# A change to a kernel

A Trainium2 kernel in Tile for eight cores. Each change is traced through the code before it is run; then its result is given, and at the end why.

## The inputs

From the reference program:

~~~python
kernel_name = 'mk_prb_d1_jaxref_r8_678f8f'
_drawn_inputs = setup_float32
def setup_float32(seed: int=0):
    np.random.seed(seed)
    _w = jnp.asarray
    def _L0_attn_setup():
        import jax, jax.numpy as jnp
        import numpy as np
        B, T, H = (4, 512, 256)
        G_EPS = 0.5
        LN_EPS = 1e-05
        INIT_STD = 0.02
        def _g_log(x):
            return jnp.where(x >= 0, jnp.log(jax.nn.relu(x) + G_EPS), -jax.nn.softplus(-x))
        key = jax.random.key(0)
        ks = jax.random.split(key, 4)
        return {'hidden_states': jax.random.normal(ks[0], (B, T, H), jnp.float32), 'W_z': jax.random.normal(ks[1], (H, H), jnp.float32) * INIT_STD, 'b_z': jnp.zeros((H,), jnp.float32), 'W_h': jax.random.normal(ks[2], (H, H), jnp.float32) * INIT_STD, 'b_h': jnp.zeros((H,), jnp.float32), 'ln_w': jnp.ones((H,), jnp.float32), 'ln_b': jnp.zeros((H,), jnp.float32), 'h0': jax.random.normal(ks[3], (H,), jnp.float32) * INIT_STD}
    _L0_attn_in = _L0_attn_setup()
    def _L0_ffn_setup():
        import jax, jax.numpy as jnp
        import numpy as np
        NUM_EXPERTS = 8
        TOP_K = 2
        HIDDEN = 256
        FFN = 704
        BATCH, SEQ = (2, 128)
        key = jax.random.key(0)
        ks = jax.random.split(key, 5)
        scale = 0.02
        hidden_states = jax.random.normal(ks[0], (BATCH, SEQ, HIDDEN), dtype=jnp.float32)
        w_gate = jax.random.normal(ks[1], (NUM_EXPERTS, HIDDEN), dtype=jnp.float32) * scale
        w1 = jax.random.normal(ks[2], (NUM_EXPERTS, FFN, HIDDEN), dtype=jnp.float32) * scale
        w2 = jax.random.normal(ks[3], (NUM_EXPERTS, HIDDEN, FFN), dtype=jnp.float32) * scale
        w3 = jax.random.normal(ks[4], (NUM_EXPERTS, FFN, HIDDEN), dtype=jnp.float32) * scale
        return {'hidden_states': hidden_states, 'w_gate': w_gate, 'w1': w1, 'w2': w2, 'w3': w3}
    _L0_ffn_in = _L0_ffn_setup()
    _d = {'L0_attn_hidden_states': _L0_attn_in['hidden_states'], 'L0_attn_W_z': _L0_attn_in['W_z'], 'L0_attn_b_z': _L0_attn_in['b_z'], 'L0_attn_W_h': _L0_attn_in['W_h'], 'L0_attn_b_h': _L0_attn_in['b_h'], 'L0_attn_ln_w': _L0_attn_in['ln_w'], 'L0_attn_ln_b': _L0_attn_in['ln_b'], 'L0_attn_h0': _L0_attn_in['h0'], 'L0_ffn_w_gate': _L0_ffn_in['w_gate'], 'L0_ffn_w1': _L0_ffn_in['w1'], 'L0_ffn_w2': _L0_ffn_in['w2'], 'L0_ffn_w3': _L0_ffn_in['w3']}
    _x0 = _d['L0_attn_hidden_states']
    _d['L0_attn_hidden_states'] = jax.random.normal(jax.random.fold_in(jax.random.key(0), 1), (2, 1024, 256), dtype=_x0.dtype)
    del _x0
    return _d
def setup_float32(seed=0):
    import zlib
    import numpy as np
    out = dict(_drawn_inputs(seed))
    spreads = {'L0_attn_b_z': (0.0, 1.18),
     'L0_attn_b_h': (0.0, 0.939),
     'L0_attn_ln_w': (1.0, 0.2),
     'L0_attn_ln_b': (0.0, 0.389)}
    factors = {'L0_attn_h0': 64.0,
     'L0_ffn_w_gate': 6.286,
     'L0_ffn_w1': 5.52,
     'L0_ffn_w2': 5.451,
     'L0_ffn_w3': 5.452,
     'L0_attn_W_h': 6.592}
    for name, (base, spread) in spreads.items():
        noise = np.random.default_rng([zlib.crc32(name.encode()), seed]).standard_normal(out[name].shape)
        drawn = base * np.exp(spread * noise) if base else spread * noise
        out[name] = jnp.asarray(drawn.astype(out[name].dtype))
    for name, factor in factors.items():
        out[name] = (out[name] * factor).astype(out[name].dtype)
    return out
def setup_inputs():
    return {k: jnp.asarray(v).astype(jnp.bfloat16) for k, v in setup_float32(0).items()}
~~~

## The kernel

This version passes the check below.

~~~python
import numpy as np
import concourse.bass as bass
from concourse import mybir
from contextlib import ExitStack
G = [list(range(8))]
C = 96
NTOT = 2 * 1025 * 256
BF = mybir.dt.bfloat16
F32 = mybir.dt.float32
U32 = mybir.dt.uint32
A = mybir.AluOpType
AF = mybir.ActivationFunctionType
AX = mybir.AxisListType
ET = mybir.EngineType
LNEXP = "natural_log_exp_and_others"
SILU = "silu_and_others"
def input_shard_spec():
    return {"L0_attn_hidden_states": (("core_a",), ("core_b", "hbm"), None)}
def kernel(tc, ins, outs):
    nc = tc.nc
    V, S, PE, GP, SY = nc.vector, nc.scalar, nc.tensor, nc.gpsimd, nc.sync
    x = ins["L0_attn_hidden_states"]
    out = outs[0]
    with ExitStack() as ctx:
        wk = ctx.enter_context(tc.sbuf_pool(name="wk", bufs=1))
        gp = ctx.enter_context(tc.sbuf_pool(name="gp", bufs=4))
        ps_l = ctx.enter_context(tc.psum_pool(name="ps_l", bufs=1))
        ps_b = ctx.enter_context(tc.psum_pool(name="ps_b", bufs=7))
        ctx.enter_context(tc.manual_schedule())
        def T(shape, dt, name):
            return wk.tile(shape, dt, name=name)
        def pb(shape, dt=F32):
            return ps_b.tile(shape, dt, name="pb")
        xt = T([128, 2, 256], BF, "xt")
        S.dma_start(out=xt[:], in_=x[0].rearrange("(n p) d -> p n d", p=128))
        S.preload_act_table_set(LNEXP)
        pid = SY.partition_id()
        w1, w2, w3 = ins["L0_ffn_w1"], ins["L0_ffn_w2"], ins["L0_ffn_w3"]
        mine = lambda w: w[bass.ds(pid, 1), :, :].rearrange("a r c -> (a r) c")
        wa = T([128, 2, 2, 704], BF, "wa")
        wb = T([128, 6, 256], BF, "wb")
        SY.dma_start_transpose(out=wa[:, :, 0, :], in_=mine(w3))
        SY.dma_start_transpose(out=wa[:, :, 1, :], in_=mine(w1))
        SY.dma_start_transpose(out=wb[:, 0:5, :], in_=mine(w2)[:, 0:640])
        w2r = T([128, 2, 64], BF, "w2r")
        SY.dma_start(out=w2r[:], in_=mine(w2)[:, 640:704].rearrange("(h p) f -> p h f", p=128))
        wg = T([128, 256], BF, "wg")
        brow = T([128, 2, 256], BF, "brow")
        epsc = T([128, 1], F32, "epsc")
        onesb = T([128, 256], BF, "onesb")
        V.memset(onesb[:], 1.0)
        V.memset(wg[:], 0.0)
        V.memset(brow[:], 0.0)
        V.memset(epsc[:], 1e-5)
        S.dma_start(out=wg[0:8, :], in_=ins["L0_ffn_w_gate"][:, :])
        wz = T([128, 2, 256], BF, "wz")
        wh = T([128, 2, 256], BF, "wh")
        S.dma_start(out=wz[:], in_=ins["L0_attn_W_z"][:, :].rearrange("(h p) d -> p h d", p=128))
        S.dma_start(out=brow[0:1, 0, :], in_=ins["L0_attn_b_z"][:].unsqueeze(0))
        S.dma_start(out=wh[:], in_=ins["L0_attn_W_h"][:, :].rearrange("(h p) d -> p h d", p=128))
        S.dma_start(out=brow[0:1, 1, :], in_=ins["L0_attn_b_h"][:].unsqueeze(0))
        h0 = T([128, 2], BF, "h0")
        SY.dma_start(out=h0[:], in_=ins["L0_attn_h0"][:].rearrange("(h p) -> p h", p=128))
        tab = np.full((8, 9), -1e30, np.float32)
        tab[:, 8] = 0.0
        for r in range(8):
            for q in range(8):
                if q // 4 == r // 4 and q < r:
                    tab[r, q] = 0.0
        table = nc.inline_tensor(tab, name="carry_mask")
        cmask = T([128, 9], F32, "cmask")
        SY.dma_start(out=cmask[:], in_=table[bass.ds(pid, 1), :].to_broadcast([128, 9]))
        lnw = T([128, 256], BF, "lnw")
        lnb = T([128, 256], BF, "lnb")
        SY.dma_start(out=lnw[:], in_=ins["L0_attn_ln_w"][:].unsqueeze(0).to_broadcast([128, 256]))
        SY.dma_start(out=lnb[:], in_=ins["L0_attn_ln_b"][:].unsqueeze(0).to_broadcast([128, 256]))
        onesf = T([128, 256], F32, "onesf")
        onesn = T([128, 128], F32, "onesn")
        ident = T([128, 128], BF, "ident")
        identf = T([128, 128], F32, "identf")
        triSf = T([128, 128], F32, "triSf")
        triS = T([128, 128], BF, "triS")
        iot = T([128, C, 8], BF, "iot")
        iota8 = T([128, 8], F32, "iota8")
        GP.affine_select(out=ident[:], in_=onesb[:, 0:128], pattern=[[-1, 128]], compare_op=A.is_equal, fill=0.0, base=0, channel_multiplier=1)
        GP.affine_select(out=triS[:], in_=onesb[:, 0:128], pattern=[[1, 128]], compare_op=A.is_gt, fill=0.0, base=0, channel_multiplier=-1)
        GP.iota(out=iota8[:], pattern=[[1, 8]], base=0, channel_multiplier=0, allow_small_or_imprecise_dtypes=True)
        GP.iota(out=iot[:], pattern=[[1, C], [0, 8]], base=1, channel_multiplier=0, allow_small_or_imprecise_dtypes=True)
        GP.memset(onesf[:], 1.0)
        GP.affine_select(out=triSf[:], in_=onesf[:, 0:128], pattern=[[1, 128]], compare_op=A.is_gt, fill=0.0, base=0, channel_multiplier=-1)
        GP.tensor_copy(identf[:], ident[:])
        GP.memset(onesn[:], 1.0 / NTOT)
        gt = T([128, 6, 2, 3, 128], BF, "gt")
        GP.memset(gt[0:64, 5], 0.0)
        GP.memset(wb[0:64, 5, :], 0.0)
        def warm(k):
            p = pb([128, 256])
            for _ in range(k):
                PE.matmul(p[:], lhsT=onesb[:, 0:128], rhs=onesb[:], start=True, stop=True)
        warm(10)
        st = T([128, 2, 6], F32, "st")
        mv = T([128, 2, 2], F32, "mv")
        for n in range(2):
            V.bn_stats(out=st[:, n, :], in_=xt[:, n, :])
        for n in range(2):
            V.bn_aggr(out=mv[:, n, :], in_=st[:, n, :])
        rstd = T([128, 2], F32, "rstd")
        pxT = pb([128, 2, 256], BF)
        for n in range(2):
            for dk in range(2):
                PE.transpose(pxT[:, dk, n * 128 : (n + 1) * 128], xt[:, n, dk * 128 : (dk + 1) * 128], ident[:])
        xT = T([128, 2, 256], BF, "xT")
        S.copy(xT[:], pxT[:])
        S.activation(rstd[:], mv[:, :, 1], AF.Ln, bias=epsc[:])
        S.activation(rstd[:], rstd[:], AF.Exp, scale=-0.5)
        pg_ = pb([128, 2, 128], BF)
        for dk in range(2):
            PE.transpose(pg_[:, dk, :], wg[:, dk * 128 : (dk + 1) * 128], ident[:])
        warm(2)
        wgT = T([128, 2, 8], BF, "wgT")
        V.tensor_copy(wgT[:], pg_[:, :, 0:8])
        lg = pb([128, 3, 8])
        for dk in range(2):
            PE.matmul(lg[:, 2, :], lhsT=onesb[:, 0:128], rhs=wgT[:, dk, :], start=dk == 0, stop=dk == 1)
        for n in range(2):
            for dk in range(2):
                PE.matmul(lg[:, n, :], lhsT=xT[:, dk, n * 128 : (n + 1) * 128], rhs=wgT[:, dk, :], start=dk == 0, stop=dk == 1)
        gs = T([128, 8], F32, "gs")
        xn = T([128, 2, 256], BF, "xn")
        V.tensor_copy(gs[:], lg[:, 2, :])
        for n in range(2):
            V.tensor_scalar(out=xn[:, n, :], in0=xt[:, n, :], scalar1=mv[:, n, 0:1], scalar2=rstd[:, n : n + 1], op0=A.subtract, op1=A.mult)
        def transpose4(src, name):
            p = pb([128, 2, 256], BF)
            for h in range(2):
                for dk in range(2):
                    PE.transpose(p[:, dk, h * 128 : (h + 1) * 128], src[:, h, dk * 128 : (dk + 1) * 128], ident[:])
            t = T([128, 2, 256], BF, name)
            S.copy(t[:], p[:])
            return t
        wzT = transpose4(wz, "wzT")
        warm(1)
        kz = pb([128, 2, 256])
        kh = pb([128, 2, 256])
        pxt = pb([128, 2, 256], BF)
        for n in range(2):
            for dk in range(2):
                PE.transpose(pxt[:, dk, n * 128 : (n + 1) * 128], xn[:, n, dk * 128 : (dk + 1) * 128], ident[:])
        xnT = T([128, 2, 256], BF, "xnT")
        S.copy(xnT[:], pxt[:])
        whT = transpose4(wh, "whT")
        lo_ = T([128, 2, 8], F32, "logits")
        t8 = T([128, 2, 8], F32, "t8")
        ix = T([128, 2, 8], U32, "ix")
        ixf = T([128, 2, 2], F32, "ixf")
        m0 = T([128, 2, 8], F32, "m0")
        m1 = T([128, 2, 8], F32, "m1")
        mask = T([128, 2, 8], BF, "mask")
        dl = T([128, 2, 8], F32, "dl")
        for n in range(2):
            V.scalar_tensor_tensor(out=lo_[:, n, :], in0=gs[:], scalar=mv[:, n, 0:1], in1=lg[:, n, :], op0=A.mult, op1=A.subtract, reverse1=True)
        for n in range(2):
            V.max(out=t8[:, n, :], in_=lo_[:, n, :])
        for n in range(2):
            V.max_index(out=ix[:, n, :], in_max=t8[:, n, :], in_values=lo_[:, n, :])
        V.tensor_copy(ixf[:], ix[:, :, 0:2])
        i8b = iota8[:].unsqueeze(1).to_broadcast([128, 2, 8])
        V.tensor_tensor(out=m0[:], in0=i8b, in1=ixf[:, :, 0:1].to_broadcast([128, 2, 8]), op=A.is_equal)
        V.tensor_tensor(out=m1[:], in0=i8b, in1=ixf[:, :, 1:2].to_broadcast([128, 2, 8]), op=A.is_equal)
        V.tensor_tensor(out=mask[:], in0=m0[:], in1=m1[:], op=A.add)
        for n in range(2):
            V.tensor_scalar(out=dl[:, n, :], in0=lo_[:, n, :], scalar1=t8[:, n, 0:1], scalar2=rstd[:, n : n + 1], op0=A.subtract, op1=A.mult)
        ex = T([128, 2, 8], F32, "ex")
        S.activation(ex[:], dl[:], AF.Exp)
        exm = T([128, 2, 8], F32, "exm")
        den = T([128, 2], F32, "den")
        rden = T([128, 2], F32, "rden")
        wt = T([128, 2, 8], BF, "wt")
        def proj(k, wT, i):
            for h in range(2):
                for dk in range(2):
                    PE.matmul(k[:, h, :], lhsT=wT[:, dk, h * 128 : (h + 1) * 128], rhs=xnT[:, dk, :], start=h == 0 and dk == 0, stop=False, skip_group_check=True)
                PE.matmul(k[:, h, :], lhsT=brow[:, i, h * 128 : (h + 1) * 128], rhs=onesb[:], start=False, stop=True, skip_group_check=True)
        proj(kz, wzT, 0)
        pos = pb([128, 2, 8])
        PE.matmul(pos[:, 0, :], lhsT=triS[:], rhs=mask[:, 0, :], start=True, stop=True)
        PE.matmul(pos[:, 1, :], lhsT=onesb[:, 0:128], rhs=mask[:, 0, :], start=True, stop=False)
        PE.matmul(pos[:, 1, :], lhsT=triS[:], rhs=mask[:, 1, :], start=False, stop=True)
        pm = T([128, 2, 8], BF, "pm")
        V.scalar_tensor_tensor(out=pm[:], in0=pos[:], scalar=1.0, in1=mask[:], op0=A.add, op1=A.mult)
        proj(kh, whT, 1)
        kzf = kz[:].rearrange("p h t -> p (h t)")
        khf = kh[:].rearrange("p h t -> p (h t)")
        P = T([128, 2, C, 8], BF, "P")
        for n in range(2):
            V.tensor_tensor(out=P[:, n, :, :], in0=iot[:], in1=pm[:, n, :].unsqueeze(1).to_broadcast([128, C, 8]), op=A.is_equal)
        wr = T([128, 2, 128], BF, "wr")
        xnf = T([128, 2, 256], F32, "xnf")
        for n in range(2):
            GP.tensor_scalar(out=xnf[:, n, :], in0=xt[:, n, :], scalar1=mv[:, n, 0:1], scalar2=rstd[:, n : n + 1], op0=A.subtract, op1=A.mult)
        for wi in range(2):
            GP.tensor_copy(wr[:, :, wi * 64 : wi * 64 + 64], wa[:, :, wi, 640:704])
        l = T([128, 512], F32, "l")
        xm = T([128, 512], F32, "xm")
        rl = T([128, 512], F32, "rl")
        l2 = T([128, 512], F32, "l2")
        gv = T([128, 512], F32, "gv")
        sp = T([128, 2, 256], F32, "sp")
        S.activation(l[:], kzf, AF.Abs)
        S.activation(l[:], l[:], AF.Exp, scale=-1.0)
        S.activation(l[:], l[:], AF.Ln, bias=1.0)
        V.tensor_tensor(out=exm[:], in0=ex[:], in1=mask[:], op=A.mult)
        V.tensor_scalar(out=xm[:], in0=khf, scalar1=0.0, scalar2=None, op0=A.min)
        S.activation(rl[:], khf, AF.Relu)
        S.activation(l2[:], xm[:], AF.Exp)
        S.activation(rl[:], rl[:], AF.Ln, bias=1.0, scale=2.0)
        S.activation(l2[:], l2[:], AF.Ln, bias=1.0)
        GP.tensor_tensor(out=gv[:], in0=rl[:], in1=xm[:], op=A.add)
        V.tensor_reduce(out=den[:], in_=exm[:], axis=AX.X, op=A.add)
        V.scalar_tensor_tensor(out=sp[:].rearrange("p h t -> p (h t)"), in0=kzf, scalar=0.0, in1=l[:], op0=A.max, op1=A.add)
        V.reciprocal(rden[:], den[:])
        V.tensor_tensor(out=wt[:], in0=exm[:], in1=rden[:].unsqueeze(2).to_broadcast([128, 2, 8]), op=A.mult)
        xg = T([128, 8, 2, C], BF, "xg")
        rx = T([128, 8, 2, C], BF, "rx")
        pgs = {}
        for n in range(2):
            for c in range(2):
                for dk in range(2):
                    if n == 0:
                        pgs[c, dk] = pb([128, C // 2, 8])
                    PE.matmul(pgs[c, dk][:], lhsT=xn[:, n, dk * 128 : (dk + 1) * 128], rhs=P[:, n, c * (C // 2) : (c + 1) * (C // 2), :], start=n == 0, stop=n == 1)
        Bx = pb([128, 2, 256])
        proj(Bx, wzT, 0)
        PE.matmul(Bx[:, 0, :], lhsT=triSf[:], rhs=sp[:, 0, :], start=False, stop=True, skip_group_check=True)
        PE.matmul(Bx[:, 1, :], lhsT=onesf[:, 0:128], rhs=sp[:, 0, :], start=False, stop=False, skip_group_check=True)
        PE.matmul(Bx[:, 1, :], lhsT=triSf[:], rhs=sp[:, 1, :], start=False, stop=True, skip_group_check=True)
        warm(16)
        for c in range(2):
            for dk in range(2):
                V.tensor_copy(xg[:, :, dk, c * (C // 2) : (c + 1) * (C // 2)].rearrange("p e s -> p s e"), pgs[c, dk][:])
        with tc.collective(replica_groups=G, shared_outs=[rx[:]], sems=1) as cc:
            i = cc.remote_dma_broadcast_einops(rx[:], xg[:], remote_sem=cc.sems[0], rearrange="R p S k f -> S p R k f")
            cc.wait_inc(cc.sems[0], i, acquire=[rx[:]])
        GP.tensor_tensor(out=gv[:, 256:512], in0=gv[:, 256:512], in1=l2[:, 256:512], op=A.subtract)
        g0 = T([128, 4, 2], F32, "g0")
        V.tensor_scalar(out=g0[:, 0, :], in0=h0[:], scalar1=0.0, scalar2=None, op0=A.min)
        V.tensor_scalar(out=g0[:, 1, :], in0=h0[:], scalar1=0.0, scalar2=None, op0=A.max)
        S.activation(g0[:, 2, :], g0[:, 0, :], AF.Exp)
        S.activation(g0[:, 2, :], g0[:, 2, :], AF.Ln, bias=1.0)
        S.activation(g0[:, 1, :], g0[:, 1, :], AF.Ln, bias=1.0, scale=2.0)
        PT = T([C, 2, 8, 128], BF, "PT")
        Pw = T([128, 2, 8, C], BF, "Pw")
        def weigh(n):
            GP.tensor_tensor(out=Pw[:, n, :, :].rearrange("p e s -> p s e"), in0=P[:, n, :, :], in1=wt[:, n, :].unsqueeze(1).to_broadcast([128, C, 8]), op=A.mult)
        def ptrans(n, eng):
            p = pb([C, 8, 128], BF)
            for e in range(8):
                PE.transpose(p[:, e, :], Pw[:, n, e, :], ident[:])
            eng(PT[:, n, :, :], p[:])
        pw2 = pb([64, 256], BF)
        for h in range(2):
            PE.transpose(pw2[:, h * 128 : (h + 1) * 128], w2r[:, h, :], ident[:])
        S.copy(wb[64:128, 5, :], pw2[:])
        M = T([128, 2, 257], F32, "M")
        V.memset(M[:, :, 0:1], -1e30)
        dd = T([128, 2, 2, 256], F32, "dd")
        Ss = T([128, 2, 256], F32, "Ss")
        ag = T([128, 9, 2, 2], F32, "ag")
        le = T([128, 2, 2], F32, "le")
        V.memset(ag[:, 8, :, 1], 1.0)
        u = T([128, 2, 256], F32, "u")
        V.tensor_tensor(out=u[:, 0, :], in0=Bx[:, 0, :], in1=gv[:, 0:256], op=A.add)
        V.tensor_tensor(out=u[:, 0, :], in0=u[:, 0, :], in1=l2[:, 0:256], op=A.subtract)
        for h in range(2):
            if h == 1:
                V.tensor_tensor(out=u[:, 1, :], in0=Bx[:, 1, :], in1=gv[:, 256:512], op=A.add)
            V.tensor_tensor_scan(out=M[:, h, 1:257], data0=u[:, h, :], data1=u[:, h, :], initial=-1e30, op0=A.max, op1=A.max)
            GP.tensor_tensor(out=dd[:, h, 0, :], in0=M[:, h, 0:256], in1=M[:, h, 1:257], op=A.subtract)
        for h in range(2):
            V.tensor_tensor(out=dd[:, h, 1, :], in0=u[:, h, :], in1=M[:, h, 1:257], op=A.subtract)
        R = T([128, 2, 256], F32, "R")
        ys = T([C, 8, 256], BF, "ys")
        def g1p(g, j):
            ps = []
            for p, wi in ((0, 1), (1, 0)):
                if j == 5 and p == 1:
                    break
                pp = pb([128, 3, 128])
                for dk in range(2):
                    w = wa[:, dk, wi, j * 128 : (j + 1) * 128] if j < 5 else wr[:, dk, :]
                    PE.matmul(pp[:, :, 0:C], lhsT=w, rhs=rx[:, 4 * g : 4 * g + 3, dk, :], start=dk == 0, stop=dk == 1, skip_group_check=True)
                    PE.matmul(pp[:, :, C:128], lhsT=w, rhs=rx[:, 4 * g + 3, dk, :].rearrange("p (t s) -> p t s", t=3), start=False, stop=dk == 1, skip_group_check=True)
                ps.append(pp)
            o = 64 if j == 5 else 0
            p1 = ps[0][o:128]
            p3 = ps[1][:] if j < 5 else ps[0][0:64]
            return p1, p3, o, g, j
        def g1v(p1, p3, o, g, j):
            s1 = gp.tile([128, 3, 128], BF, name="s1")
            S.activation(s1[o:128], p1, AF.Silu)
            V.tensor_tensor(out=gt[o:128, j, g, :, :], in0=s1[o:128], in1=p3, op=A.mult)
        def g2p(g, t):
            py = pb([128, 256])
            for c in range(6):
                PE.matmul(py[:], lhsT=gt[:, c, g, t, :], rhs=wb[:, c, :], start=c == 0, stop=c == 5)
            return py
        def g2v(py, g, t, eng):
            eng(ys[:, 4 * g + t, :], py[0:C])
            eng(ys[32 * t : 32 * t + 32, 4 * g + 3, :], py[C:128])
        for h in range(2):
            S.activation(dd[:, h, :, :], dd[:, h, :, :], AF.Exp)
        S.preload_act_table_set(SILU)
        for h in range(2):
            V.tensor_tensor_scan(out=Ss[:, h, :], data0=dd[:, h, 0, :], data1=dd[:, h, 1, :], initial=0.0, op0=A.mult, op1=A.add)
            if h == 0:
                V.tensor_copy(le[:, :, 0], M[:, :, 256])
        V.tensor_copy(le[:, :, 1], Ss[:, :, 255])
        V.tensor_tensor(out=R[:], in0=kz[:], in1=sp[:], op=A.subtract)
        V.tensor_tensor(out=R[:], in0=R[:], in1=Bx[:], op=A.subtract)
        GP.tensor_tensor(out=g0[:, 0, :], in0=g0[:, 0, :], in1=g0[:, 2, :], op=A.subtract)
        GP.tensor_tensor(out=g0[:, 0, :], in0=g0[:, 0, :], in1=g0[:, 1, :], op=A.add)
        GP.tensor_copy(ag[:, 8, :, 0], g0[:, 0, :])
        with tc.collective(replica_groups=G, shared_outs=[ag[:, 0:8]], sems=1) as cc:
            i = cc.remote_dma_broadcast_einops(ag[:, 0:8], le[:], remote_sem=cc.sems[0], repeat="R p h f -> S p R h f")
            cc.wait_inc(cc.sems[0], i, acquire=[ag[:, 0:8]])
        for j in range(3):
            g1v(*g1p(0, j))
        cM = T([128, 2, 9], F32, "cM")
        mc = T([128, 2], F32, "mc")
        Sc = T([128, 2], F32, "Sc")
        Mn = T([128, 2, 256], F32, "Mn")
        ea = T([128, 2, 256], F32, "ea")
        eb = T([128, 2, 256], F32, "eb")
        V.tensor_tensor(out=cM[:], in0=ag[:, :, :, 0].rearrange("p r h -> p h r"), in1=cmask[:].unsqueeze(1).to_broadcast([128, 2, 9]), op=A.add)
        V.tensor_reduce(out=mc[:], in_=cM[:], axis=AX.X, op=A.max)
        for h in range(2):
            V.tensor_scalar(out=Mn[:, h, :], in0=M[:, h, 1:257], scalar1=mc[:, h : h + 1], scalar2=None, op0=A.max)
            GP.tensor_tensor(out=ea[:, h, :], in0=M[:, h, 1:257], in1=Mn[:, h, :], op=A.subtract)
        V.tensor_tensor(out=cM[:], in0=cM[:], in1=mc[:].unsqueeze(2).to_broadcast([128, 2, 9]), op=A.subtract)
        for j in range(3, 6):
            g1v(*g1p(0, j))
        S.preload_act_table_set(LNEXP)
        sl = T([128, 2], F32, "sl")
        sg = T([128, 9, 2], F32, "sg")
        sq0 = T([128, 2], F32, "sq0")
        sln = T([128, 2], F32, "sln")
        S.activation(cM[:], cM[:], AF.Exp)
        V.tensor_tensor(out=cM[:], in0=cM[:], in1=ag[:, :, :, 1].rearrange("p r h -> p h r"), op=A.mult)
        V.tensor_reduce(out=Sc[:], in_=cM[:], axis=AX.X, op=A.add)
        for h in range(2):
            GP.tensor_tensor(out=R[:, h, :], in0=Mn[:, h, :], in1=R[:, h, :], op=A.add)
            S.activation(ea[:, h, :], ea[:, h, :], AF.Exp)
            S.activation(eb[:, h, :], Mn[:, h, :], AF.Exp, scale=-1.0, bias=mc[:, h : h + 1])
            V.tensor_tensor(out=Ss[:, h, :], in0=Ss[:, h, :], in1=ea[:, h, :], op=A.mult)
            V.scalar_tensor_tensor(out=Ss[:, h, :], in0=eb[:, h, :], scalar=Sc[:, h : h + 1], in1=Ss[:, h, :], op0=A.mult, op1=A.add)
        for h in range(2):
            S.activation(Ss[:, h, :], Ss[:, h, :], AF.Ln)
            V.scalar_tensor_tensor(out=Ss[:, h, :], in0=Ss[:, h, :], scalar=1.0, in1=R[:, h, :], op0=A.mult, op1=A.add, accum_out=sln[:, h : h + 1])
        lhT = ps_l.tile([128, 2, 256], F32, name="lhT")
        lhf = lhT[:].rearrange("p n f -> p (n f)")
        q = [g2p(0, 0), g2p(0, 1), g2p(0, 2)]
        weigh(0)
        for t in range(3):
            g2v(q[t], 0, t, V.tensor_copy)
        V.tensor_reduce(out=sg[:, 8, 0:1], in_=g0[:, 0, :], axis=AX.X, op=A.add)
        V.tensor_tensor(out=sq0[:], in0=g0[:, 0, :], in1=g0[:, 0, :], op=A.mult)
        V.tensor_reduce(out=sg[:, 8, 1:2], in_=sq0[:], axis=AX.X, op=A.add)
        V.tensor_scalar(out=sg[:, 8, :], in0=sg[:, 8, :], scalar1=2.0, scalar2=None, op0=A.mult)
        b0 = g1p(1, 0)
        for h in range(2):
            for n in range(2):
                PE.matmul(lhT[:, n, h * 128 : (h + 1) * 128], lhsT=Ss[:, h, n * 128 : (n + 1) * 128], rhs=identf[:], start=h == 0 and n == 0, stop=True, skip_group_check=True)
        b1 = g1p(1, 1)
        junk = T([128, 512], F32, "junk")
        S.activation(junk[:], lhf, AF.Square, accum_out=sl[:, 1:2])
        V.tensor_reduce(out=sl[:, 0:1], in_=sln[:], axis=AX.X, op=A.add)
        with tc.collective(replica_groups=G, shared_outs=[sg[:, 0:8, :]], sems=1) as cc:
            i = cc.remote_dma_broadcast_einops(sg[:, 0:8, :], sl[:], remote_sem=cc.sems[0], repeat="R p f -> S p R f")
            cc.wait_inc(cc.sems[0], i, acquire=[sg[:, 0:8, :]])
        S.preload_act_table_set(SILU)
        weigh(1)
        pre = T([128, 2, 256], F32, "pre")
        for n in range(2):
            GP.tensor_tensor(out=pre[:, n, :], in0=xt[:, n, :], in1=lnb[:], op=A.add)
        g1v(*b0)
        g1v(*b1)
        for j in range(2, 6):
            g1v(*g1p(1, j))
        S.preload_act_table_set(LNEXP)
        ss = T([128, 2], F32, "ss")
        V.tensor_reduce(out=ss[:], in_=sg[:].rearrange("p r f -> p f r"), axis=AX.X, op=A.add)
        ptrans(0, V.tensor_copy)
        pst = pb([128, 2])
        PE.matmul(pst[:], lhsT=onesn[:], rhs=ss[:], start=True, stop=True)
        q = [g2p(1, 0), g2p(1, 1), g2p(1, 2)]
        ry = T([C, 8, 256], BF, "ry")
        mm = T([128, 2], F32, "mm")
        V.tensor_copy(mm[:], pst[:])
        vv = T([128, 2], F32, "vv")
        V.scalar_tensor_tensor(out=vv[:, 0:1], in0=mm[:, 0:1], scalar=mm[:, 0:1], in1=mm[:, 1:2], op0=A.mult, op1=A.subtract)
        S.activation(vv[:, 0:1], vv[:, 0:1], AF.Ln, scale=-float(NTOT) / (NTOT - 1))
        S.activation(vv[:, 0:1], vv[:, 0:1], AF.Exp, scale=-0.5)
        g2v(q[0], 1, 0, V.tensor_copy)
        V.scalar_tensor_tensor(out=vv[:, 1:2], in0=mm[:, 0:1], scalar=-1.0, in1=vv[:, 0:1], op0=A.mult, op1=A.mult)
        hs = T([128, 2, 256], F32, "hs")
        st2 = T([128, 2, 6], F32, "st2")
        mv2 = T([128, 2, 2], F32, "mv2")
        rs2 = T([128, 2], F32, "rs2")
        for n in range(2):
            S.activation(hs[:, n, :], lhT[:, n, :], AF.Exp, bias=vv[:, 1:2], scale=vv[:, 0:1])
        g2v(q[1], 1, 1, V.tensor_copy)
        g2v(q[2], 1, 2, S.copy)
        ptrans(1, S.copy)
        warm(14)
        for n in range(2):
            V.tensor_tensor(out=hs[:, n, :], in0=hs[:, n, :], in1=xnf[:, n, :], op=A.add)
            V.bn_stats(out=st2[:, n, :], in_=hs[:, n, :])
            V.bn_aggr(out=mv2[:, n, :], in_=st2[:, n, :])
        with tc.collective(replica_groups=G, shared_outs=[ry[:]], sems=1) as cc:
            i = cc.remote_dma_broadcast_einops(ry[:], ys[:], remote_sem=cc.sems[0], rearrange="R p S f -> S p R f")
            cc.wait_inc(cc.sems[0], i, acquire=[ry[:]])
        for n in range(2):
            S.activation(rs2[:, n : n + 1], mv2[:, n, 1:2], AF.Ln, bias=epsc[:])
            S.activation(rs2[:, n : n + 1], rs2[:, n : n + 1], AF.Exp, scale=-0.5)
        for n in range(2):
            V.scalar_tensor_tensor(out=hs[:, n, :], in0=hs[:, n, :], scalar=mv2[:, n, 0:1], in1=lnw[:], op0=A.subtract, op1=A.mult)
        for n in range(2):
            V.scalar_tensor_tensor(out=pre[:, n, :], in0=hs[:, n, :], scalar=rs2[:, n : n + 1], in1=pre[:, n, :], op0=A.mult, op1=A.add)
        ob = T([128, 2, 256], BF, "ob")
        ov = out[:, :, :].rearrange("b t d -> (b t) d").rearrange("(r n p) d -> p r n d", n=2, p=128)
        fin = [T([128, 8, 256], BF, f"fin{n}") for n in range(2)]
        with tc.collective(replica_groups=G, shared_outs=[f[:] for f in fin], sems=4) as cc:
            incs = []
            for n in range(2):
                pf = pb([128, 256])
                for e in range(8):
                    PE.matmul(pf[:], lhsT=PT[:, n, e, :], rhs=ry[:, e, :], start=e == 0, stop=e == 7)
                V.tensor_tensor(out=ob[:, n, :], in0=pre[:, n, :], in1=pf[:], op=A.add)
                for q in range(2):
                    w = slice(q * 64, q * 64 + 64)
                    incs.append(cc.remote_dma_broadcast_einops(fin[n][w], ob[w, n, :], remote_sem=cc.sems[2 * n + q], repeat="R p f -> S p R f"))
            for k in range(4):
                cc.wait_inc(cc.sems[k], incs[k], acquire=[fin[k // 2][(k % 2) * 64 : (k % 2) * 64 + 64]])
        for k in range(4):
            n, w = k // 2, slice((k % 2) * 64, (k % 2) * 64 + 64)
            (S if k % 2 else SY).dma_start(out=ov[w, :, n, :], in_=fin[n][w])
~~~

## The check

Each version is built for the chip and then run in the instruction-level simulator with its race detector on. The run must end, and the outputs must be finite and agree with the reference within bounds. A version can fail by a data race, a semaphore race, a deadlock, NaN or inf, wrong values, a read of memory that it has not written, or a refusal by the build. The simulator fills memory that was never written with NaN and refuses most reads of bytes that still belong to an earlier tile. Tile gives a tile its slot at its first write; tiles of one tag take their slots in the order in which the code first writes them, while other ready work may be reordered; a deadlock over slots is found when the kernel is built.

## Change 1, to the kernel above

~~~diff
--- before.py
+++ after.py
@@ -12,6 +12,7 @@
 AF = mybir.ActivationFunctionType
 AX = mybir.AxisListType
 ET = mybir.EngineType
+ENGS = mybir.ALL_ENGINES
 LNEXP = "natural_log_exp_and_others"
 SILU = "silu_and_others"
 def input_shard_spec():
@@ -234,6 +235,9 @@
         PE.matmul(Bx[:, 0, :], lhsT=triSf[:], rhs=sp[:, 0, :], start=False, stop=True, skip_group_check=True)
         PE.matmul(Bx[:, 1, :], lhsT=onesf[:, 0:128], rhs=sp[:, 0, :], start=False, stop=False, skip_group_check=True)
         PE.matmul(Bx[:, 1, :], lhsT=triSf[:], rhs=sp[:, 1, :], start=False, stop=True, skip_group_check=True)
+        cnt = pb([128, 8])
+        for n in range(2):
+            PE.matmul(cnt[:], lhsT=onesb[:, 0:128], rhs=mask[:, n, :], start=n == 0, stop=n == 1)
         warm(16)
         for c in range(2):
             for dk in range(2):
@@ -278,6 +282,12 @@
             GP.tensor_tensor(out=dd[:, h, 0, :], in0=M[:, h, 0:256], in1=M[:, h, 1:257], op=A.subtract)
         for h in range(2):
             V.tensor_tensor(out=dd[:, h, 1, :], in0=u[:, h, :], in1=M[:, h, 1:257], op=A.subtract)
+        cmax = T([128, 1], F32, "cmax")
+        flag = T([128, 1], mybir.dt.int32, "flag")
+        wov = T([128, 8, 2], F32, "wov")
+        V.tensor_reduce(out=cmax[:], in_=cnt[:], axis=AX.X, op=A.max)
+        V.scalar_tensor_tensor(out=wov[:].rearrange("p e n -> p n e"), in0=pm[:], scalar=C + 0.5, in1=wt[:], op0=A.is_gt, op1=A.mult)
+        V.tensor_scalar(out=flag[:], in0=cmax[:], scalar1=C + 0.5, scalar2=None, op0=A.is_gt)
         R = T([128, 2, 256], F32, "R")
         ys = T([C, 8, 256], BF, "ys")
         def g1p(g, j):
@@ -323,6 +333,9 @@
         with tc.collective(replica_groups=G, shared_outs=[ag[:, 0:8]], sems=1) as cc:
             i = cc.remote_dma_broadcast_einops(ag[:, 0:8], le[:], remote_sem=cc.sems[0], repeat="R p h f -> S p R h f")
             cc.wait_inc(cc.sems[0], i, acquire=[ag[:, 0:8]])
+        pre = T([128, 2, 256], F32, "pre")
+        for n in range(2):
+            GP.tensor_tensor(out=pre[:, n, :], in0=xt[:, n, :], in1=lnb[:], op=A.add)
         for j in range(3):
             g1v(*g1p(0, j))
         cM = T([128, 2, 9], F32, "cM")
@@ -356,9 +369,54 @@
         for h in range(2):
             S.activation(Ss[:, h, :], Ss[:, h, :], AF.Ln)
             V.scalar_tensor_tensor(out=Ss[:, h, :], in0=Ss[:, h, :], scalar=1.0, in1=R[:, h, :], op0=A.mult, op1=A.add, accum_out=sln[:, h : h + 1])
+        q = [g2p(0, 0), g2p(0, 1), g2p(0, 2)]
+        fn = {k: T([128, 6, 256], BF, f"fn{k}") for k in (1, 3)}
+        fn2 = T([128, 2, 704], BF, "fn2")
+        fT = T([128, 6, 6, 128], BF, "fT")
+        fs = T([128, 2, 256], BF, "fs")
+        fg = T([128, 6, 256], BF, "fg")
+        fy = T([128, 256], F32, "fy")
+        wsh = T([128, 7, 2], F32, "wsh")
+        ovf = nc.values_load(flag[0:1, 0:1], engines=ENGS, min_val=0, max_val=1)
+        with tc.If(ovf > 0):
+            S.preload_act_table_set(SILU)
+            with tc.For_i(0, 8, 1) as e:
+                for k, w in ((1, w1), (3, w3)):
+                    SY.dma_start(out=fn[k][:, 0:5, :], in_=w[bass.ds(e, 1), 0:640, :].rearrange("a (j p) d -> p (a j) d", p=128))
+                    SY.dma_start(out=fn[k][0:64, 5, :], in_=w[bass.ds(e, 1), 640:704, :].rearrange("a p d -> p (a d)"))
+                SY.dma_start(out=fn2[:], in_=w2[bass.ds(e, 1), :, :].rearrange("a (h p) f -> p (a h) f", p=128))
+                for j in range(6):
+                    z = 128 if j < 5 else 64
+                    f = slice(j * 128, j * 128 + z)
+                    p = pb([128, 6, 128], BF)
+                    for h in range(2):
+                        PE.transpose(p[:, h, 0:z], fn[1][0:z, j, h * 128 : (h + 1) * 128], ident[0:z, 0:z])
+                        PE.transpose(p[:, 2 + h, 0:z], fn[3][0:z, j, h * 128 : (h + 1) * 128], ident[0:z, 0:z])
+                        PE.transpose(p[0:z, 4 + h, :], fn2[:, h, f], ident[:])
+                    if j < 5:
+                        S.copy(fT[:, j], p[:])
+                    else:
+                        S.copy(fT[:, j, 0:4, 0:z], p[:, 0:4, 0:z])
+                        S.copy(fT[0:z, j, 4:6, :], p[0:z, 4:6, :])
+                    pu = pb([128, 2, 256])
+                    for k in range(2):
+                        for dk in range(2):
+                            PE.matmul(pu[0:z, k, :], lhsT=fT[:, j, 2 * k + dk, 0:z], rhs=xnT[:, dk, :], start=k == 0 and dk == 0, stop=dk == 1, skip_group_check=True)
+                    S.activation(fs[0:z, 0, :], pu[0:z, 0, :], AF.Silu)
+                    S.copy(fs[0:z, 1, :], pu[0:z, 1, :])
+                    GP.tensor_tensor(out=fg[0:z, j, :], in0=fs[0:z, 0, :], in1=fs[0:z, 1, :], op=A.mult)
+                for n in range(2):
+                    p = pb([128, 256])
+                    for j in range(6):
+                        z = 128 if j < 5 else 64
+                        PE.matmul(p[:], lhsT=fg[0:z, j, n * 128 : (n + 1) * 128], rhs=fT[0:z, j, 4:6, :], start=j == 0, stop=j == 5)
+                    S.activation(fy[:], p[:], AF.Copy, scale=wov[:, 0, n : n + 1])
+                    GP.tensor_tensor(out=pre[:, n, :], in0=fy[:], in1=pre[:, n, :], op=A.add)
+                GP.tensor_copy(wsh[:], wov[:, 1:8, :])
+                GP.tensor_copy(wov[:, 0:7, :], wsh[:])
+            S.preload_act_table_set(LNEXP)
         lhT = ps_l.tile([128, 2, 256], F32, name="lhT")
         lhf = lhT[:].rearrange("p n f -> p (n f)")
-        q = [g2p(0, 0), g2p(0, 1), g2p(0, 2)]
         weigh(0)
         for t in range(3):
             g2v(q[t], 0, t, V.tensor_copy)
@@ -366,10 +424,10 @@
         V.tensor_tensor(out=sq0[:], in0=g0[:, 0, :], in1=g0[:, 0, :], op=A.mult)
         V.tensor_reduce(out=sg[:, 8, 1:2], in_=sq0[:], axis=AX.X, op=A.add)
         V.tensor_scalar(out=sg[:, 8, :], in0=sg[:, 8, :], scalar1=2.0, scalar2=None, op0=A.mult)
-        b0 = g1p(1, 0)
         for h in range(2):
             for n in range(2):
                 PE.matmul(lhT[:, n, h * 128 : (h + 1) * 128], lhsT=Ss[:, h, n * 128 : (n + 1) * 128], rhs=identf[:], start=h == 0 and n == 0, stop=True, skip_group_check=True)
+        b0 = g1p(1, 0)
         b1 = g1p(1, 1)
         junk = T([128, 512], F32, "junk")
         S.activation(junk[:], lhf, AF.Square, accum_out=sl[:, 1:2])
@@ -379,9 +437,6 @@
             cc.wait_inc(cc.sems[0], i, acquire=[sg[:, 0:8, :]])
         S.preload_act_table_set(SILU)
         weigh(1)
-        pre = T([128, 2, 256], F32, "pre")
-        for n in range(2):
-            GP.tensor_tensor(out=pre[:, n, :], in0=xt[:, n, :], in1=lnb[:], op=A.add)
         g1v(*b0)
         g1v(*b1)
         for j in range(2, 6):
~~~

### Trace

1. The diff in order.
 - New constant `ENGS`.
 - `cnt`, a `pb` tile [128,8] F32, with two matmuls from `mask`, between `Bx` and `warm(16)`.
 - `cmax`, `flag`, `wov` and three vector instructions after the `dd` subtractions.
 - `pre` and its two GpSimd additions move up behind the `ag` collective.
 - `q` (three `pb` tiles) moves ahead of `lhT`. New tiles `fn1`, `fn3`, `fn2`, `fT`, `fs`, `fg`, `fy`, `wsh`.
 - `values_load` of `flag`, a `tc.If` with a `tc.For_i` of eight trips and `pb` tiles `p`, `pu`.
 - `b0 = g1p(1, 0)` moves behind the `lhT` matmuls.

2. PSUM slots at `cnt`. The `pb` tag has 7 slots and `lhT` has the eighth bank. In code order, `lg` was last read by the `lo_` instructions, `pos` by `pm`, and `kh` by `xm` and the Relu into `rl`. Still open are `kz` (read by `R`), four `pgs` tiles and `Bx`, which makes 6. `cnt` is the 7th. The tile of `warm(16)` is the 8th, where it used to be the 7th.

3. Does the 8th tile close a cycle? Its first matmul on PE needs a released slot. The next release is `pgs[0, 0]`, after `V.tensor_copy(xg...)` with c=0, dk=0, which stands behind `warm(16)` in the code but on another engine. That copy needs the n=1 matmul into `pgs[0, 0]`, issued on PE before `warm`, and the earlier vector work `exm`, `xm`, `den`, `sp`, `rden`, `wt`. Their inputs are `kz`, `kh`, `ex`, `mask`, `l`, all independent of `warm`. The vector copy can therefore run while PE waits. `cnt` itself is read much later, but its slot is not needed for this. No cycle between engines follows. A strictly global emission order under `manual_schedule()` would not find the slot; the printed lines do not show such an order, so this stays a risk.

4. Slots up to `R`. After the `xg` copies, `kz`, `Bx`, `cnt` are open (3), and `pw2` makes 4. `cmax` releases `cnt` before `g1p(0, 0)`. `u` and `R` read `Bx`, which is unaffected. Each `g1p(0, j)` takes at most 2, with at most `kz`, `Bx` beside it. No shortage.

5. Accumulation into `cnt`. n=0 has `start=True`, n=1 `stop=True`, with the full 128 columns of `onesb` as lhsT, so every partition gets the column sum over 256 tokens. By the Trainium skill's PSUM page, `first_mm` clears the bits of its own bank only, and `cnt` has its own bank. `Bx` finished its matmuls in another bank. Closed.

6. The three vector instructions. `cmax` reads one PSUM tensor. `wov` is F32, viewed as [128,2,8], from `pm` and `wt`, both [128,2,8] and both written earlier. `pm` is position plus one, at most 256, exact in bf16. `flag` receives 0 or 1 and is int32 in SBUF, a legal output. All of `cmax` is written, so `flag[0:1, 0:1]` is defined.

7. Is the branch taken with these inputs? `P` compares `pm` with 1..96, so a token beyond 96 would have been dropped by the kernel that passes. The check agreed with the reference, so either no core overflows or a dropped share stayed within bounds. If taken, the branch adds the missing share with the weight `wov`; if not taken, the result is the old one. Its contents must still build and be sound.

8. `pre` moved up: `xt` and `lnb` are loaded long before, nobody else writes `pre` before the final `scalar_tensor_tensor` except the branch, and that instruction, which updates it in place, is its next reader outside the branch. Same values, same engine. Closed by `in0=xt[:, n, :], in1=lnb[:]`.

9. `q` moved up. `g2p(0, t)` reads `gt[:, c, 0, t, :]` for c=0..5 and `wb`. `gt` for g=0 is complete after `g1v(*g1p(0, j))`, j=3..5; `gt[0:64, 5]` is zeroed by GpSimd and `wb[64:128, 5]` copied from `pw2`. All precede. Three slots stay open over the If and four remain.

10. The branch's slots: per j, `p` is read by `S.copy` and `pu` by two activations. Open at once: 3 + 1 + 1 = 5. Later trips use the freed slots. `p` is [128,6,128] BF, 1536 bytes; `pu` is 2048 bytes; both fit a bank.

11. The loop by hand, e=0, j=0: z=128, `fn[1][0:128, 0, 0:128]` is transposed to [128 hidden, 128 ffn] and `fn2[:, h, 0:128]` to [ffn, hidden]. `fT[:, 0]` gets all six. `pu` k=0 sums w1 over dk, k=1 sums w3; `start` is set only at k=0, dk=0, and k=1 finds cleared bits in the same bank, so it overwrites first. Middle trip e=4, j=2 is the same with weights shifted four times by `wsh`. j=5: z=64, `f` is 640:704, the `fn[1]` and `fn[3]` transposes use `ident[0:64, 0:64]`, and `fT[:, 5, 0:4, 0:64]` and `fT[0:64, 5, 4:6, :]` are written. Readers take `fT[:, 5, .., 0:64]`, `fg[0:64, 5]` and `fT[0:64, 5, 4:6]`, exactly what was written.

12. The shift: e=7 still reads `wov[:, 0]`, which holds the original expert 7 after seven shifts. `wsh` is copied out before `wov[:, 0:7]` is overwritten, so no overlap inside one instruction. The activation's read of `wov` precedes the GpSimd write and is a tracked dependency.

13. Operands. GpSimd instructions in the branch touch `fs`, `fg`, `fy`, `pre`, `wov`, `wsh`, all SBUF. DMAs are uncast bf16 on SP, with no transpose. The rearrangement `(a j)` has a=1. The last matmul has an output [128,256] and a moving operand `fT[0:z, j, 4:6, :]` of [z,2,128]: 256 elements both, within one bank. The passing code matches dimensions in its own calls, so a builder demanding equal rank would refuse; the printed lines do not show that demand, and the Trainium skill does not say.

14. Tables: Silu and Copy run after `preload_act_table_set(SILU)`, and LNEXP is restored before leaving. If skipped, LNEXP is already active from before `S.activation(cM...)`. The following `Square` runs in the same set as before.

15. Collectives around the branch: `ag` is waited by `cc.wait_inc` before it, `sg` is opened after it. Different cores may take different sides, yet no remote transfer lies inside. A slow core only delays its peers. Barriers in the loop are among the engines of one core, and all engines load `ovf` through `ENGS`.

16. `b0` after the `lhT` matmuls: at that point `q` is evicted by `g2v`. `b0` and `b1` hold 4 slots until `g1v`. `lhT` has its own pool and its `start` is only at h=0, n=0. No mutual wait.

17. Space: additions are 3072×2 + 2816 + 9216 + 1024 + 3072 + 1024, about 23 KB per partition, over roughly 100 KB. Closed.

18. Weighing. No certain fault was found. The riskiest new access is the `warm(16)` tile as eighth in a seven-slot tag; `V.tensor_copy(xg...)`, which depends on nothing behind it, frees the slot. Next is build acceptance of the branch: the rank mismatch, `ALL_ENGINES`, `values_load`. The forecast is a pass, with a slot deadlock at build as the main alternative.

Verdict before the run: it passes the check (chance of passing: 66 in 100).

### Result

The version deadlocked.

~~~text
concourse.bass_interp.DeadlockException: Deadlock detected!
Tile pb_587 (needed by I-568, BassTileConditionalBlock from kernel.py::381) is waiting for a slot of tag 'pb' (without tag= or offset=, a tile's tag is its name) of pool 'ps_b' (bufs=7); only 3 of that tag's slots are held (by pb_525, pb_532, pb_539), but this control-flow block can't start until as many are free as its body uses.
If the tiles on a line above must be live at the same time, raise bufs= for their tag or give some of them another tag.
Core 0, ins I-706, InstTensorTensor from kernel.py::258 deadlocked waiting for instruction I-568, BassTileConditionalBlock from kernel.py::381 to start in instruction I-706
Core 0, ins I-707, InstTensorCopy from kernel.py::318 deadlocked waiting for instruction I-568, BassTileConditionalBlock from kernel.py::381 to start in instruction I-707
Core 0, ins I-708, InstTensorCopy from kernel.py::319 deadlocked waiting for instruction I-707, InstTensorCopy from kernel.py::318 to start in instruction I-708
Core 0, ins I-709, InstTensorCopy from kernel.py::318 deadlocked waiting for instruction I-708, InstTensorCopy from kernel.py::319 to start in instruction I-709
Core 0, ins I-710, InstTensorCopy from kernel.py::319 deadlocked waiting for instruction I-709, InstTensorCopy from kernel.py::318 to start in instruction I-710
Core 0, ins I-711, InstTensorCopy from kernel.py::318 deadlocked waiting for instruction I-710, InstTensorCopy from kernel.py::319 to start in instruction I-711
Core 0, ins I-713, InstTensorReduce from kernel.py::423 deadlocked waiting for instruction I-712, InstTensorCopy from kernel.py::319 to start in instruction I-713
Core 0, ins I-714, InstTensorTensor from kernel.py::424 deadlocked waiting for instruction I-713, InstTensorReduce from kernel.py::423 to start in instruction I-714
Core 0, ins I-715, InstTensorReduce from kernel.py::425 deadlocked waitin
~~~

## Trying a fix

The message says that I-568, the `BassTileConditionalBlock` needing `pb_587`, cannot start: `pb_525`, `pb_532` and `pb_539` hold 3 of 7 slots, so the body needs more than the 4 left. The moved line `q = [g2p(0, 0), g2p(0, 1), g2p(0, 2)]` holds three tiles across `tc.If`. Their only readers, the copies in `g2v` (lines 318 and 319, I-707 to I-712), follow the block and wait for it, directly or in a chain. The body traces 14 `pb` tiles and likely rotates through all 7 slots; five open at once is the wrong measure. The message is cut after the reduction of line 425. A repair must evict all three before the block. Moving the `g2v` loop up does this and keeps the early `q`; moving `q` back would also do, but undoes a line.

~~~diff
--- before.py
+++ after.py
@@ -371,4 +371,6 @@
             V.scalar_tensor_tensor(out=Ss[:, h, :], in0=Ss[:, h, :], scalar=1.0, in1=R[:, h, :], op0=A.mult, op1=A.add, accum_out=sln[:, h : h + 1])
         q = [g2p(0, 0), g2p(0, 1), g2p(0, 2)]
+        for t in range(3):
+            g2v(q[t], 0, t, V.tensor_copy)
         fn = {k: T([128, 6, 256], BF, f"fn{k}") for k in (1, 3)}
         fn2 = T([128, 2, 704], BF, "fn2")
@@ -419,6 +421,4 @@
         lhf = lhT[:].rearrange("p n f -> p (n f)")
         weigh(0)
-        for t in range(3):
-            g2v(q[t], 0, t, V.tensor_copy)
         V.tensor_reduce(out=sg[:, 8, 0:1], in_=g0[:, 0, :], axis=AX.X, op=A.add)
         V.tensor_tensor(out=sq0[:], in0=g0[:, 0, :], in1=g0[:, 0, :], op=A.mult)
~~~

At the block every earlier `pb` tile now has its last reader in front: `kz` and `Bx` at `R`, the `g1p` pairs at `g1v`, and `q` at the moved copies. All seven slots can be free. The copies need only `q` and `ys`, and no space is added. Afterwards `b0` and `b1` hold four slots. The remaining risk lies in the block, which has not yet run: the loop, register load or tables may hide a second fault. Chance of passing: 80 in 100.

The patched version passed the check.

The run confirms that with the three evictions ahead of the block the slots suffice; the patched version was not run on a chip. It does not show how many slots the body uses, so "all 7" stays a likely reading, nor that moving `q` back would pass. "A repair must evict all three before the block" was too strong: the message shows only that four free slots are too few, so fewer evictions might do if the body uses fewer than 7, and with `q` moved back nothing of it would be held at the block. The patch cures the fault and keeps the early `q`. It gives up leaving those copies until after the block, which must now await their slots' release.

## Why change 1 failed

A control-flow block "can't start until as many are free as its body uses": the build message states this rule, and it follows from scheduling an `If` as one unit. Ordinary instructions instead take a slot at each tile's first write and can use one that an earlier tile has just released. Before the change this tag met no such block, and the `g2v` copies emptied `q` soon after it was filled, with no block between.

On a chip. The build stops while the instructions are being ordered, so no program exists and nothing reaches a chip.

The trace in hindsight. Step 10 went wrong: "Open at once: 3 + 1 + 1 = 5. Later trips use the freed slots." It counted the body as straight-line code, where a release lets the next tile in, and never asked what the block needs before it starts, nor who frees `q`. Step 9 noted "four remain" and stopped there, and step 16 saw the eviction without linking it to the block.

Step 18 named a slot deadlock as the alternative, but at `warm(16)`. The message reports none there, and the patched version keeps `cnt`. Step 17's additions come to 23,296 bytes plus the small tiles, which is right, but "over roughly 100 KB" was never added up. The rank doubt of step 13 is answered by the patched version, which keeps `rhs=fT[0:z, j, 4:6, :]` against a [128,256] output and passes the build.

To carry over. When a `tc.If` or loop body that creates tiles of a rotating tag is inserted, or a tile's write or use is moved across one, compare the slots the body uses with those free at its entry, counting as held every tile of that tag first written before the block whose last use does not come before it. Releases inside the body do not help the block to start.
